# A change to a kernel

A Trainium2 kernel in raw Bass. Each change is traced through the code before it is run; then its result is given, and at the end why.

## The inputs

From the reference program:

~~~python
kernel_name = 'mk_gps_d2_gnn_r32_e562d3'
~~~

The reference program's inputs, by name, type and shape:

~~~text
x: float32 [625, 256]
src: int32 [20000]
dst: int32 [20000]
L0_gnn_W_l: float32 [256, 256]
L0_gnn_W_r: float32 [256, 256]
L0_gnn_att: float32 [4, 64]
L0_gnn_bias: float32 [256]
L0_gnn_gamma: float32 [256]
L0_gnn_beta: float32 [256]
L0_mix_ln1_g: float32 [256]
L0_mix_ln1_b: float32 [256]
L0_mix_Wx: float32 [256, 256]
L0_mix_bx: float32 [256]
L0_mix_Wq: float32 [32, 4]
L0_mix_Wk: float32 [32, 4]
L0_mix_Wv: float32 [32, 32]
L0_mix_Wo: float32 [256, 256]
L0_mix_bo: float32 [256]
L0_mix_ln2_g: float32 [256]
L0_mix_ln2_b: float32 [256]
L0_mix_W1: float32 [256, 1024]
L0_mix_b1: float32 [1024]
L0_mix_W2: float32 [1024, 256]
L0_mix_b2: float32 [256]
L0_ffn_gate_w: float32 [256, 16]
L0_ffn_gate_b: float32 [16]
L0_ffn_w1: float32 [16, 256, 512]
L0_ffn_w2: float32 [16, 256, 512]
L0_ffn_w3: float32 [16, 512, 256]
L1_gnn_Wq: float32 [256, 256]
L1_gnn_bq: float32 [256]
L1_gnn_Wk: float32 [256, 256]
L1_gnn_bk: float32 [256]
L1_gnn_Wv: float32 [256, 256]
L1_gnn_bv: float32 [256]
L1_gnn_Wskip: float32 [256, 256]
L1_gnn_bskip: float32 [256]
L1_gnn_Wgate: float32 [1, 768]
L1_gnn_bgate: float32 [1]
L1_gnn_ln_w: float32 [256]
L1_gnn_ln_b: float32 [256]
L1_gnn_prelu_a: float32 []
L1_mix_kln_weight: float32 [8, 1, 32]
L1_mix_kln_bias: float32 [8, 1, 32]
L1_mix_vln_weight: float32 [8, 1, 32]
L1_mix_vln_bias: float32 [8, 1, 32]
L1_ffn_ln1_w: float32 [256]
L1_ffn_ln2_w: float32 [256]
L1_ffn_wq: float32 [256, 256]
L1_ffn_wk: float32 [128, 256]
L1_ffn_wv: float32 [128, 256]
L1_ffn_wo: float32 [256, 256]
L1_ffn_router_w: float32 [8, 256]
L1_ffn_w1: float32 [8, 682, 256]
L1_ffn_w2: float32 [8, 256, 682]
L1_ffn_w3: float32 [8, 682, 256]
~~~

## The kernel

This version passes the check below. Parts that the changes do not touch are left out, as marked.

~~~python
from contextlib import ExitStack
import numpy as np
import concourse.bass as bass
from concourse import mybir
ALU = mybir.AluOpType
ACT = mybir.ActivationFunctionType
AX = mybir.AxisListType
F32 = mybir.dt.float32
BF16 = mybir.dt.bfloat16
FP16 = mybir.dt.float16
I32 = mybir.dt.int32
U32 = mybir.dt.uint32
N, D, E = 625, 256, 20000
P, T = 125, 5
K2 = D // 128
CHUNKS = [(0, 375, (0, 1, 2)), (375, 250, (3, 4))]
H = 4
HD = D // H
EC = E // P
G = 5
NG = EC // G
NBLK = 8
DH = D // NBLK
KR = 4
FF = 4 * D
# ... lines 26 to 28 left out
BIG = 1e30
OH = N + 1
BANKS = 8
VECS = [["att", "g_bias", "g_gamma", "g_beta", "ln1_g", "ln1_b", "bo", "ln2_g", "ln2_b", "b2"],
        ["bv", "bskip", "wg_skip", "wg_rst", "wg_diff", "ln_w", "ln_b", "kln_w", "kln_b", "vln_w", "vln_b",
         "rms1", "rms2"]]
V_GATEB = len(VECS[0]) * D
V_SIZE0 = V_GATEB + NE0
V_BGATE = len(VECS[1]) * D
V_PRELU = V_BGATE + 1
V_SIZE = V_PRELU + 1
FB_BX, FB_B1, FB_BQ, FB_BK, FB_SIZE = 0, 2, 10, 12, 14
WCOLS = [[("lr", 512), ("wx", 256), ("wo", 256), ("w1", FF), ("gate0", NE0)],
         [("gq", 256), ("gk", 256), ("gvs", 512), ("aq", 256), ("aqr", 256), ("ak", 256), ("akr", 256), ("av", 128),
          ("ao", 256), ("gate1", NE1)]]
WOFF, W_SIZES = {}, []
# ... lines 45 to 54 left out
    def __init__(self, eng, sem, base=0):
        self.eng, self.sem, self.base, self.n = eng, sem, base, 0
    def note(self, ins):
        self.n += 1
        return ins.then_inc(self.sem, 1)
    def fence(self):
        self.eng.wait_ge(self.sem, self.base + self.n)
    def link(self, ins):
        self.note(ins)
        self.fence()
ARENA = 18436
def build(nc, x_in, src_in, dst_in, vec0_in, vec1_in, fb_in, w0_in, w1_in, w2_in, mixw_in, exp0_in, exp1_in,
          exp1r_in, rope_in, out):
    ctx = ExitStack()
    with ctx:
        sems = {}
        def sem(name):
            if name not in sems:
                sems[name] = ctx.enter_context(nc.semaphore(name))
            return sems[name]
        def sb(name, shape, dt=F32):
            return ctx.enter_context(nc.sbuf_tensor(name, shape, dt))
        xl_tab = nc.dram_tensor("xl_tab", [N, D], F32).ap()
        xr_tab = nc.dram_tensor("xr_tab", [N, D], F32).ap()
        pair_scores = nc.dram_tensor("pair_scores", [N * N, H], F32).ap()
# ... lines 80 to 114 left out
        arena = sb("arena", [128, ARENA])
# ... lines 116 to 138 left out
        banks = [ctx.enter_context(nc.psum_tensor(f"bank{b}", [128, 512], F32)) for b in range(BANKS)]
# ... lines 140 to 145 left out
        def V(layer, name):
            i = VECS[layer].index(name) * D
            return vec[:, i:i + D].unsqueeze(1).to_broadcast([P, T, D])
        def Vt(layer, name, width=D):
            i = VECS[layer].index(name) * D
            return vec[:, i:i + width]
        def W(name, k):
            o, c = WOFF[name]
            return wres[:, k, o:o + c]
        def got(eng, name):
            b, n, _ = ticket[name if isinstance(name, tuple) else (name,)]
            eng.wait_ge(full[b], n)
            return banks[b], free[b]
        def read_out(eng, *key):
            last = {}
            for name, (b, _, n) in ticket.items():
                if name[:len(key)] == key:
                    last[b] = max(last.get(b, 0), n)
            assert last, key
            for b, n in last.items():
                eng.wait_ge(free[b], n)
        steps = [(m, h) for m in range(T) for h in range(H)]
        causal_tiles = lambda m: m + 1
        all_tiles = lambda m: T
        def chunks_upto(ns):
            found = []
            for c, (off, w, tiles) in enumerate(CHUNKS):
                tiles = [t for t in tiles if t < ns]
                if tiles:
                    found.append((c, off, len(tiles) * P, tiles))
            return found
        block = ctx.enter_context(nc.Block())
        @block.tensor
        def _(pe):
            def group(name):
                b = ring["at"] % ring["n"]
                ring["at"] += 1
                return bank_for(name, b)
            def bank_for(name, b):
                if uses[b]:
                    pe.wait_ge(free[b], uses[b])
                uses[b] += 1
                fulls[b] += 1
                ticket[name if isinstance(name, tuple) else (name,)] = (b, fulls[b], uses[b])
                return banks[b], full[b]
            def all_free():
                for b in range(BANKS):
                    pe.wait_ge(free[b], uses[b])
            def to_fm(name, src):
                for k in range(K2):
                    for c, (off, w, tiles) in enumerate(CHUNKS):
                        bank, done = group((name, k, c))
                        for t in tiles:
                            mm = pe.transpose(bank[:, t * P - off:t * P - off + P],
                                              src[:, t, k * 128:(k + 1) * 128], ident[0:P, 0:P])
                        mm.then_inc(done, 1)
            def linear_tm(name, f, rhs, width, ks=K2):
                for t in range(T):
                    bank, done = group((name, t))
                    for k in range(ks):
                        mm = pe.matmul(bank[0:P, 0:width], f[:, k, t * P:(t + 1) * P], rhs(k),
                                       start=(k == 0), stop=(k == ks - 1))
                    mm.then_inc(done, 1)
            def linear_fm(name, f, weights, m_tiles, ks=K2):
                for m in range(m_tiles):
                    for c, (off, w, _) in enumerate(CHUNKS):
                        bank, done = group((name, m, c))
                        for k in range(ks):
                            mm = pe.matmul(bank[:, 0:w], W(weights, k)[:, m * 128:(m + 1) * 128],
                                           f[:, k, off:off + w], start=(k == 0), stop=(k == ks - 1))
                        mm.then_inc(done, 1)
# ... lines 217 to 238 left out
                                   start=(k == 0), stop=(k == 1))
                mm.then_inc(done, 1)
            pe.wait_ge(sem("ksoft"), 1)
            bank, done = group("kN")
            for t in range(T):
                mm = pe.transpose(bank[0:P, t * 32:t * 32 + 32], fd[0:32, 0, t * P:(t + 1) * P], ident[0:32, 0:32])
            mm.then_inc(done, 1)
            pe.wait_ge(sem("qsoft"), 1)
            for c, (off, w, tiles) in enumerate(CHUNKS):
                bank, done = group(("qT", c))
                for t in tiles:
                    mm = pe.transpose(bank[0:32, t * P - off:t * P - off + P], te[:, t, 0:32], ident[0:P, 0:P])
                mm.then_inc(done, 1)
            read_out(pe, "kN")
            read_out(pe, "qv")
            bank, done = group("kv")
            for t in range(T):
                mm = pe.matmul(bank[0:32, 0:D], te[:, t, 32:64], td[:, t, :], start=(t == 0), stop=(t == T - 1))
            mm.then_inc(done, 1)
            read_out(pe, "kv")
            read_out(pe, "qT")
            for m in range(K2):
                for c, (off, w, _) in enumerate(CHUNKS):
                    bank, done = group(("qkv", m, c))
                    pe.matmul(bank[:, 0:w], kvbd[:, m * 128:(m + 1) * 128], fd[0:32, 1, off:off + w],
                              start=True, stop=True).then_inc(done, 1)
            read_out(pe, "qkv")
            linear_tm("attn", fb_, lambda k: W("wo", k), D)
            pe.wait_ge(sem("h2"), 1)
            to_fm("h2T", ta)
            read_out(pe, "h2T")
            linear_fm("m1", fb_, "w1", FF // 128)
            read_out(pe, "m1")
            pe.wait_ge(sem("w2_in"), 16)
            linear_tm("m2", mlp, lambda k: w2[:, k, :], D, ks=FF // 128)
            REST = N - 512
            all_free()
            pe.wait_ge(sem("zero16"), 1)
            def zeros(first):
                for m in range(T):
                    pe.matmul(banks[m][0:P, 0:512], zero16[0:1, 0:P], zero16[0:1, 0:512], start=first, stop=not first,
                              skip_group_check=True)
                pe.matmul(banks[5][0:P, 0:4 * REST], zero16[0:1, 0:P], zero16[0:1, 0:4 * REST], start=first,
                          stop=not first, skip_group_check=True)
                return pe.matmul(banks[6][0:P, 0:REST], zero16[0:1, 0:P], zero16[0:1, 0:REST], start=first,
                                 stop=not first, skip_group_check=True)
            zeros(True)
            with pe.Fori(0, NG // 4) as i:
                for b in range(4):
                    s = b % 2
                    pe.wait_ge(sem("onehot"), i * 4 + (b + 1))
                    for j in range(G):
                        for m in range(T):
                            lhsT = oh[:, s, 1, j, m * P:(m + 1) * P]
                            pe.matmul(banks[m][0:P, 0:512], lhsT, oh[:, s, 0, j, 0:512], start=False, stop=False,
                                      skip_group_check=True)
                            rest = banks[5][0:P, m * REST:(m + 1) * REST] if m < 4 else banks[6][0:P, 0:REST]
                            mm = pe.matmul(rest, lhsT, oh[:, s, 0, j, 512:N], start=False, stop=False,
                                           skip_group_check=True)
                    mm.then_inc(sem("onehot_used"), 1)
            zeros(False).then_inc(sem("counted"), 1)
            pe.wait_ge(sem("counts_out"), 1)
            def attend(name, scores, v_rows, tiles_of):
                ring["n"] = 6
                def turn(i):
                    pe.wait_ge(sem(name + "_prob"), i + 1)
                    for c, off, w, tiles in chunks_upto(tiles_of(steps[i][0])):
                        bank, done = group((name, "pT", i, c))
                        for t in tiles:
                            mm = pe.transpose(bank[0:P, t * P - off:t * P - off + P],
                                              prob[:, i % 3, t * P:(t + 1) * P], ident[0:P, 0:P])
                        mm.then_inc(done, 1)
                def sum_v(i):
                    m, h = steps[i]
                    b = 6 + m % 2
                    if h == 0 and uses[b]:
                        pe.wait_ge(free[b], uses[b])
                    read_out(pe, name, "pT", i)
                    for t in range(tiles_of(m)):
                        mm = pe.matmul(banks[b][0:P, h * HD:(h + 1) * HD], probT[:, i % 3, t * P:(t + 1) * P],
                                       v_rows(t, h), start=(t == 0), stop=(t == tiles_of(m) - 1))
                    mm.then_inc(sem(name + "_sum"), 1)
                    if h == H - 1:
                        uses[b] += 1
                        ticket[(name, "agg", m)] = (b, 0, uses[b])
                for i in range(len(steps) + 2):
                    if i < len(steps) and scores:
                        scores(i, *steps[i])
                    if 1 <= i <= len(steps):
                        turn(i - 1)
                    if i >= 2:
                        sum_v(i - 2)
                ring["n"] = BANKS
            attend("l0", None, lambda t, h: xlr[:, t, h * HD:(h + 1) * HD], all_tiles)
            def experts(name, f, n_exp, loads, hts, w_in, w_out):
                all_free()
                units = 2 * len(hts)
                def hidden(e, s):
                    pe.wait_ge(sem(f"{name}_w{s}"), ((e - s) * 8 + 16) * loads)
                    for m, (mo, mw) in enumerate(hts):
                        for c, (off, w, _) in enumerate(CHUNKS):
                            u = m * 2 + c
                            if not (isinstance(e, int) and e == 0 and u < 2):
                                pe.wait_ge(sem(name + "_mul"), e * units + (u - 1))
                            for q in range(2):
                                for k in range(K2):
                                    mm = pe.matmul(banks[2 * c + q][0:mw, 0:w], w_in(s, q, k, mo, mw),
                                                   f[:, k, off:off + w], start=(k == 0), stop=(k == 1))
                            mm.then_inc(sem(name + "_hid"), 1)
                def output(e, s):
                    pe.wait_ge(sem(name + "_mul"), (e + 1) * units)
                    for t in range(T):
                        if t == 0 and not (isinstance(e, int) and e == 0):
                            pe.wait_ge(sem(name + "_acc"), e * T)
                        if t == 4:
                            pe.wait_ge(sem(name + "_acc"), e * T + 1)
                        for m, (mo, mw) in enumerate(hts):
                            mm = pe.matmul(banks[4 + t % 4][0:P, 0:D], hid[0:mw, s, m, t * P:(t + 1) * P],
                                           w_out(s, m), start=(m == 0), stop=(m == len(hts) - 1))
                        mm.then_inc(sem(name + "_out"), 1)
                hidden(0, 0)
                hidden(1, 1)
                output(0, 0)
                with pe.Fori(1, n_exp // 2) as i:
                    hidden(i * 2, 0)
                    output(i * 2 - 1, 1)
                    hidden(i * 2 + 1, 1)
                    output(i * 2, 0)
                output(n_exp - 1, 1)
            pe.wait_ge(sem("xn1"), T)
            to_fm("xnT1", xn)
            read_out(pe, "xnT1")
            linear_tm("gate0", fa, lambda k: W("gate0", k), NE0)
            experts("e0", fa, NE0, 1, HT0,
                    lambda s, q, k, mo, mw: exw[:, s, (q * 2 + k) * HID0 + mo:(q * 2 + k) * HID0 + mo + mw],
                    lambda s, m: exw[:, s, 4 * HID0 + m * D:4 * HID0 + (m + 1) * D])
            pe.wait_ge(sem("e0_acc"), NE0 * T)
            pe.wait_ge(sem("xn2"), T)
            to_fm("xnT2", xn)
            read_out(pe, "xnT2")
            pe.wait_ge(sem("w1_in"), 16)
            linear_fm("gq", fa, "gq", K2)
            linear_fm("gk", fa, "gk", K2)
            linear_tm("gvs", fa, lambda k: W("gvs", k), 2 * D)
            pe.wait_ge(sem("cmix"), 1)
            for k in range(K2):
                bank, done = group(("ckv", k))
                for t in range(T):
                    mm = pe.matmul(bank[:, 0:128], ta[:, t, k * 128:(k + 1) * 128], tb[:, t, k * 128:(k + 1) * 128],
                                   start=(t == 0), stop=(t == T - 1))
                mm.then_inc(done, 1)
            read_out(pe, "ckv")
            for t in range(T):
                bank, done = group(("cout", t))
                for k in range(K2):
                    mm = pe.matmul(bank[0:P, k * 128:(k + 1) * 128], fa[:, k, t * P:(t + 1) * P], ckv[:, k, :],
                                   start=True, stop=True)
                mm.then_inc(done, 1)
            read_out(pe, "gq")
            read_out(pe, "gk")
            read_out(pe, "gvs")
            def l1_scores(i, m, h):
                r, k = (h % 2) * HD, h // 2
                for c, (off, w, _) in enumerate(CHUNKS):
                    bank, done = group(("l1", "s", i, c))
                    pe.matmul(bank[0:P, 0:w], fc[r:r + HD, k, m * P:(m + 1) * P], fb_[r:r + HD, k, off:off + w],
                              start=True, stop=True).then_inc(done, 1)
            attend("l1", l1_scores, lambda t, h: xlr[:, t, h * HD:(h + 1) * HD], all_tiles)
            pe.wait_ge(sem("ah"), 1)
            to_fm("ahT", ta)
            read_out(pe, "ahT")
            for name in ("aq", "aqr", "ak", "akr"):
                linear_fm(name, fa, name, K2)
            linear_tm("av", fa, lambda k: W("av", k), 128)
            pe.wait_ge(sem("roped"), 8)
            read_out(pe, "av")
            def l2_scores(i, m, h):
                r, g = (h % 2) * HD, h // 2
                for c, off, w, _ in chunks_upto(m + 1):
                    bank, done = group(("l2", "s", i, c))
                    pe.matmul(bank[0:P, 0:w], fb_[r:r + HD, g, m * P:(m + 1) * P], fc[r:r + HD, g, off:off + w],
                              start=True, stop=True).then_inc(done, 1)
# ... lines 421 to 433 left out
        def _(dve):
            own = Chain(dve, sem("dve_own"))
            v = nc.vector
            def inverse_root(dst, src, times, plus):
                n = dst.shape[1]
                val, bits, sq = root[:, 0, 0:n], root[:, 1, 0:n], root[:, 2, 0:n]
                own.link(v.tensor_scalar(val, src, times, plus, ALU.mult, ALU.add))
                own.link(v.tensor_scalar(bits.bitcast(I32), val.bitcast(I32), 1, None, ALU.logical_shift_right))
                own.link(v.tensor_scalar(dst.bitcast(I32), bits.bitcast(I32), -1.0, float(0x5F3759DF), ALU.mult,
                                         ALU.add))
                for _ in range(3):
                    own.link(v.tensor_tensor(sq, dst, dst, ALU.mult))
                    own.link(v.scalar_tensor_tensor(sq, sq, -0.5, val, ALU.mult, ALU.mult))
                    own.link(v.scalar_tensor_tensor(dst, sq, 1.5, dst, ALU.add, ALU.mult))
            def layernorm(src, dst, eps, done):
                for t in range(T):
                    own.note(v.bn_stats(stats[:, t, :], src[:, t, :]))
                own.fence()
                for t in range(T):
                    own.note(v.bn_aggr(mv[:, t, :], stats[:, t, :]))
                own.fence()
                inverse_root(rstd[:, :], mv[:, :, 1], 1.0, eps)
                for t in range(T):
                    v.tensor_scalar(dst[:, t, :], src[:, t, :], mv[:, t, 0:1], rstd[:, t:t + 1], ALU.subtract,
                                    ALU.mult).then_inc(done[0], 1)
                dve.wait_ge(done[0], done[1])
            def affine(dst, layer, g, b, done):
                own.link(v.tensor_tensor(dst[:, :, :], dst[:, :, :], V(layer, g), ALU.mult))
                v.tensor_tensor(dst[:, :, :], dst[:, :, :], V(layer, b), ALU.add).then_inc(done, 1)
            def rmsnorm(src, dst, weight, junk, done):
                for t in range(T):
                    own.note(v.tensor_tensor_reduce(junk[:, t, :], src[:, t, :], src[:, t, :], 1.0 / D, 0.0, ALU.mult,
                                                    ALU.add, rsum[:, t:t + 1]))
                own.fence()
                inverse_root(rstd[:, :], rsum[:, :], 1.0, 1e-6)
                for t in range(T):
                    ins = v.scalar_tensor_tensor(dst[:, t, :], src[:, t, :], rstd[:, t:t + 1], Vt(1, weight), ALU.mult,
                                                 ALU.mult)
                ins.then_inc(done, 1)
            def from_fm(name, dst):
                for c, (off, w, _) in enumerate(CHUNKS):
                    bank, freed = got(dve, (name, 1, c))
                    v.tensor_copy(dst[:, 1, off:off + w], bank[:, 0:w]).then_inc(freed, 1)
# ... lines 477 to 518 left out
            def spread(a):
                return a.unsqueeze(3).to_broadcast([P, T, NBLK, KR])
            own.link(v.tensor_reduce(qst, q4, AX.X, ALU.max))
            v.tensor_tensor(q4, q4, spread(qst), ALU.subtract).then_inc(sem("qshift"), 1)
            dve.wait_ge(sem("kexp"), 1)
            own.link(v.reciprocal(kstat[:, 0:1], kstat[:, 2:3]))
            v.tensor_scalar(fd[0:32, 0, :], fd[0:32, 0, :], kstat[:, 0:1], None, ALU.mult).then_inc(sem("ksoft"), 1)
            dve.wait_ge(sem("qexp"), 1)
            own.link(v.tensor_reduce(qst, q4, AX.X, ALU.add))
            own.link(v.reciprocal(qsu, qst))
            v.tensor_tensor(q4, q4, spread(qsu), ALU.mult).then_inc(sem("qsoft"), 1)
            bank, freed = got(dve, "kN")
            v.tensor_copy(te[:, :, 32:64], bank[0:P, 0:160].rearrange("p (t r) -> p t r", t=T))\
                .then_inc(freed, 1)
            for c, (off, w, _) in enumerate(CHUNKS):
                bank, freed = got(dve, ("qT", c))
                v.tensor_copy(fd[0:32, 1, off:off + w], bank[0:32, 0:w]).then_inc(freed, 1)
            bank, freed = got(dve, "kv")
            dve.wait_ge(sem("blocks"), 1)
            v.tensor_tensor(kvbd[:, :], bank[0:32, 0:D], block4[:, :], ALU.mult)\
                .then_inc(freed, 1)
            for c, (off, w, _) in enumerate(CHUNKS):
                bank, freed = got(dve, ("qkv", 1, c))
                v.tensor_copy(fb_[:, 1, off:off + w], bank[:, 0:w]).then_inc(freed, 1)
            for t in range(T):
                bank, freed = got(dve, ("attn", t))
                v.tensor_tensor(tb[:, t, :], bank[0:P, 0:D], tb[:, t, :], ALU.add).then_inc(freed, 1)
            read_out(dve, "attn")
            layernorm(tb, ta, 1e-5, (sem("ln2"), T))
            affine(ta, 0, "ln2_g", "ln2_b", sem("h2"))
            own.link(v.tensor_tensor(tb[:, :, :], tb[:, :, :], V(0, "b2"), ALU.add))
            from_fm("h2T", fb_)
            for t in range(T):
                bank, freed = got(dve, ("m2", t))
                v.tensor_tensor(tb[:, t, :], bank[0:P, 0:D], tb[:, t, :], ALU.add).then_inc(freed, 1)
            read_out(dve, "m2")
            def copy_indices(g, b):
                for w, a in enumerate((srci, dsti, celli)):
                    ins = v.tensor_copy(idx_ring[:, b % 4, w, :], a[:, bass.ds(g * G, G)])
                ins.then_inc(sem("indices"), 1)
            def edge_group(g, b, ch):
                s = b % 2
                static = isinstance(g, int)
                if not (static and g < 2):
                    dve.wait_ge(sem("onehot_used"), g - 1)
                for j in range(G):
                    for w, a in enumerate((srcf, dstf)):
                        ins = v.tensor_scalar(oh[:, s, w, j, :], iota_n[:, :], a[:, bass.ds(g * G + j, 1)], None,
                                              ALU.is_equal)
                ins.then_inc(sem("onehot"), 1)
                dve.wait_ge(sem(f"gathered{s}"), (g - s) * (G * 16) + 2 * G * 16)
                zl, zr = gat[:, s, 0, :], gat[:, s, 1, :]
                ch.link(v.tensor_tensor(zl, zl, zr, ALU.add))
                ch.link(v.scalar_tensor_tensor(zr, zl, 0.2, zl, ALU.mult, ALU.max))
                ch.link(v.tensor_tensor(zl.rearrange("p (g c) -> p g c", g=G), zr.rearrange("p (g c) -> p g c", g=G),
                                        Vt(0, "att").unsqueeze(1).to_broadcast([P, G, D]), ALU.mult))
                if not (static and g < 2):
                    dve.wait_ge(sem("scattered"), (g - 1) * (G * 16))
                v.tensor_reduce(sc_ring[:, s, :, :].rearrange("p g h -> p (g h)"),
                                zl.rearrange("p (a c) -> p a c", c=HD), AX.X, ALU.add).then_inc(sem("scored"), 1)
                if not (static and g + 2 >= NG):
                    copy_indices(g + 2, b + 2)
            dve.wait_ge(sem("iotas"), 2)
            copy_indices(0, 0)
            copy_indices(1, 1)
            ch = Chain(dve, sem("edge_own"))
            for b in range(4):
                edge_group(b, b, ch)
            per = ch.n
            with dve.Fori(1, NG // 4 - 1) as i:
                ch = Chain(dve, sem("edge_own"), i * per)
                for b in range(4):
                    edge_group(i * 4 + b, b, ch)
            ch = Chain(dve, sem("edge_own"), (NG // 4 - 1) * per)
            for b in range(4):
                edge_group(NG - 4 + b, b, ch)
            REST = N - 512
            dve.wait_ge(sem("counted"), 1)
            dve.wait_ge(sem("zeros_out"), T * 16)
            for m in range(T):
                own.note(v.tensor_copy(cnt[:, m, 0:512], banks[m][0:P, :]))
            own.note(v.tensor_copy(cnt[:, 0:4, 512:N], banks[5][0:P, 0:4 * REST].rearrange("p (m n) -> p m n", m=4)))
            v.tensor_copy(cnt[:, 4, 512:N], banks[6][0:P, 0:REST]).then_inc(sem("counts_out"), 1)
            own.fence()
            dve.wait_ge(sem("counts_out"), 1)
            own.link(v.tensor_scalar(nmask[:, :, :], cnt[:, :, :], 0.0, -BIG, ALU.is_equal, ALU.mult))
            def attend(name, take_scores, tiles_of, weigh, guard, dst):
                def maxima(i):
                    m, h = steps[i]
                    take_scores(i, m, h)
                    v.tensor_scalar(rneg[:, i:i + 1], rmx[:, i:i + 1], -1.0, None, ALU.mult)\
                        .then_inc(sem(name + "_max"), 1)
                def weights(i):
                    if not weigh:
                        return
                    m, h = steps[i]
                    dve.wait_ge(sem(name + "_exp"), i + 1)
                    if i >= 3:
                        read_out(dve, name, "pT", i - 3)
                    v.tensor_tensor_reduce(prob[:, i % 3, :], expd[:, i % 3, :], cnt[:, m, :], 1.0, 0.0, ALU.mult,
                                           ALU.add, rden[:, i:i + 1]).then_inc(sem(name + "_prob"), 1)
                def normalize(m):
                    cols = slice(m * H, (m + 1) * H)
                    dve.wait_ge(sem(name + "_prob"), (m + 1) * H)
                    own.link(guard(rrec[:, cols], rden[:, cols]))
                    own.link(v.reciprocal(rrec[:, cols], rrec[:, cols]))
                    dve.wait_ge(sem(name + "_sum"), (m + 1) * H)
                    b = 6 + m % 2
                    v.tensor_tensor(dst[:, m, :].rearrange("p (h c) -> p h c", h=H),
                                    banks[b][0:P, 0:D].rearrange("p (h c) -> p h c", h=H),
                                    rrec[:, cols].unsqueeze(2).to_broadcast([P, H, HD]), ALU.mult)\
                        .then_inc(free[b], 1)
                n = len(steps)
                for i in range(n + 1):
                    if i < n:
                        maxima(i)
                    if i >= 1:
                        weights(i - 1)
                    if i >= 6 and (i - 6) % H == 0:
                        normalize((i - 6) // H)
                normalize(T - 1)
                read_out(dve, name, "agg")
            def l0_take(i, m, h):
                dve.wait_ge(sem(f"sdense{m % 2}"), 16 * (m // 2 + 1))
                v.tensor_tensor_reduce(masked[:, i % 3, :], sdense[:, m % 2, :, h], nmask[:, m, :], 1.0, -3e38,
                                       ALU.add, ALU.max, rmx[:, i:i + 1]).then_inc(sem("l0_taken"), 1)
                dve.wait_ge(sem("l0_taken"), i + 1)
            def from_banks(name, mask, scale, tiles_of):
                def take(i, m, h):
                    parts = chunks_upto(tiles_of(m))
                    for c, off, w, _ in parts:
                        bank, freed = got(dve, (name, "s", i, c))
                        v.tensor_tensor_reduce(
                            masked[:, i % 3, off:off + w], bank[0:P, 0:w], mask(m, off, w), scale, -3e38,
                            ALU.add, ALU.max, (rmx if c == 0 else rmx_a)[:, i:i + 1]).then_inc(freed, 1)
                    read_out(dve, name, "s", i)
                    if len(parts) == 2:
                        own.link(v.tensor_tensor(rmx[:, i:i + 1], rmx[:, i:i + 1], rmx_a[:, i:i + 1], ALU.max))
                return take
            attend("l0", l0_take, all_tiles, True,
                   lambda o, a: v.tensor_scalar(o, a, 1e-16, None, ALU.add), te)
            own.link(v.tensor_tensor(te[:, :, :], te[:, :, :], V(0, "g_bias"), ALU.add))
            v.tensor_scalar(tc[:, :, :], te[:, :, :], 0.0, None, ALU.min).then_inc(sem("elu_min"), 1)
            dve.wait_ge(sem("elu_exp"), 1)
            own.link(v.scalar_tensor_tensor(te[:, :, :], te[:, :, :], 0.0, tc[:, :, :], ALU.max, ALU.add))
            own.link(v.scalar_tensor_tensor(te[:, :, :], te[:, :, :], -1.0, xn[:, :, :], ALU.add, ALU.add))
            layernorm(te, ta, 1e-5, (sem("ln_g0"), T))
            affine(ta, 0, "g_gamma", "g_beta", sem("g0"))
            dve.wait_ge(sem("g0"), 1)
            own.link(v.tensor_tensor(x[:, :, :], x[:, :, :], ta[:, :, :], ALU.add))
            own.link(v.tensor_tensor(x[:, :, :], x[:, :, :], tb[:, :, :], ALU.add))
            def route(name, ne, bias, eps, out_disp):
                for t in range(T):
                    bank, freed = got(dve, (name, t))
                    if bias is None:
                        ins = v.tensor_copy(lg[:, t, 0:ne], bank[0:P, 0:ne])
                    else:
                        ins = v.tensor_tensor(lg[:, t, 0:ne], bank[0:P, 0:ne], bias, ALU.add)
                    ins.then_inc(freed, 1)
                read_out(dve, name)
                wide = lambda a: a[:, :].unsqueeze(2).to_broadcast([P, T, ne])
                own.link(v.tensor_reduce(rmax[:, :], lg[:, :, 0:ne], AX.X, ALU.max))
                v.tensor_tensor(lg[:, :, 0:ne], lg[:, :, 0:ne], wide(rmax), ALU.subtract).then_inc(sem(name + "_sh"), 1)
                dve.wait_ge(sem(name + "_exp"), 1)
                own.link(v.tensor_reduce(rsum[:, :], pr[:, :, 0:ne], AX.X, ALU.add))
                own.link(v.reciprocal(rinv[:, :], rsum[:, :]))
                own.link(v.tensor_tensor(pr[:, :, 0:ne], pr[:, :, 0:ne], wide(rinv), ALU.mult))
                for t in range(T):
                    own.note(v.max(top8[:, t, :], pr[:, t, 0:ne]))
                own.fence()
                for t in range(T):
                    own.note(v.max_index(topi[:, t, :], top8[:, t, :], pr[:, t, 0:ne]))
                own.note(v.tensor_tensor(rsum[:, :], top8[:, :, 0], top8[:, :, 1], ALU.add))
                own.fence()
                own.note(v.tensor_copy(topf[:, :, :], topi[:, :, :]))
                own.link(v.tensor_scalar(rsum[:, :], rsum[:, :], eps, None, ALU.add))
                own.link(v.reciprocal(rinv[:, :], rsum[:, :]))
                own.link(v.tensor_tensor(wtop[:, :, :], top8[:, :, 0:2],
                                         rinv[:, :].unsqueeze(2).to_broadcast([P, T, 2]), ALU.mult))
                for t in range(T):
                    for j, d in enumerate((out_disp, disp2)):
                        own.note(v.tensor_scalar(d[:, t, 0:ne], iota_e[:, 0:ne], topf[:, t, j:j + 1],
                                                 wtop[:, t, j:j + 1], ALU.is_equal, ALU.mult))
                own.fence()
                own.link(v.tensor_tensor(out_disp[:, :, 0:ne], out_disp[:, :, 0:ne], disp2[:, :, 0:ne], ALU.add))
            def experts(name, n_exp, hts):
                units = 2 * len(hts)
                def multiply(e, s):
                    if not (isinstance(e, int) and e < 2):
                        dve.wait_ge(sem(name + "_out"), (e - 1) * T)
                    for m, (mo, mw) in enumerate(hts):
                        for c, (off, w, _) in enumerate(CHUNKS):
                            dve.wait_ge(sem(name + "_silu"), e * units + (m * 2 + c + 1))
                            v.tensor_tensor(hid[0:mw, s, m, off:off + w], banks[2 * c + 1][0:mw, 0:w],
                                            silu[0:mw, c, 0:w], ALU.mult).then_inc(sem(name + "_mul"), 1)
                def accumulate(e):
                    for t in range(T):
                        dve.wait_ge(sem(name + "_out"), e * T + (t + 1))
                        if not (isinstance(e, int) and e == 0):
                            dve.wait_ge(sem(name + "_acc"), (e - 1) * T + (t + 1))
                        v.scalar_tensor_tensor(x[:, t, :], banks[4 + t % 4][0:P, 0:D], disp[:, t, bass.ds(e, 1)],
                                               x[:, t, :], ALU.mult, ALU.add).then_inc(sem(name + "_acc"), 1)
                multiply(0, 0)
                multiply(1, 1)
                accumulate(0)
                with dve.Fori(1, n_exp // 2) as i:
                    multiply(i * 2, 0)
                    accumulate(i * 2 - 1)
                    multiply(i * 2 + 1, 1)
                    accumulate(i * 2)
                accumulate(n_exp - 1)
                dve.wait_ge(sem(name + "_acc"), n_exp * T)
# ... lines 731 to 790 left out
            own.link(v.tensor_tensor(x[:, :, :], x[:, :, :], ta[:, :, :], ALU.add))
            read_out(dve, "cout")
            own.link(v.tensor_tensor(x[:, :, :], x[:, :, :], tc[:, :, :], ALU.add))
            layernorm(x, xn, 1e-5, (sem("xn3"), T))
            rmsnorm(xn, ta, "rms1", tb, sem("ah"))
            from_fm("ahT", fa)
            dve.wait_ge(sem("rope_in"), 16)
            for name, f in (("aq", fb_), ("ak", fc)):
                for m in range(K2):
                    for c, (off, w, _) in enumerate(CHUNKS):
                        bank, freed = got(dve, (name, m, c))
                        v.tensor_tensor(f[:, m, off:off + w], bank[:, 0:w], rope[:, 0, off:off + w],
                                        ALU.mult).then_inc(freed, 1)
                read_out(dve, name)
                for m in range(K2):
                    for c, (off, w, _) in enumerate(CHUNKS):
                        bank, freed = got(dve, (name + "r", m, c))
                        v.tensor_tensor(fd[:, m, off:off + w], bank[:, 0:w], rope[:, 1, off:off + w],
                                        ALU.mult).then_inc(freed, 1)
                        read_out(dve, name + "r", m, c)
                        v.tensor_tensor(f[:, m, off:off + w], f[:, m, off:off + w], fd[:, m, off:off + w], ALU.add)\
                            .then_inc(sem("roped"), 1)
            for t in range(T):
                bank, freed = got(dve, ("av", t))
                v.tensor_copy(td[:, t, 0:128], bank[0:P, 0:128]).then_inc(freed, 1)
            attend("l2", from_banks("l2", lambda m, off, w: lower[:, (T - 1 - m) * P + off:(T - 1 - m) * P + off + w],
                                    HD ** -0.5, causal_tiles),
                   causal_tiles, False, lambda o, a: v.tensor_copy(o, a), te)
            from_fm("yT", fa)
            for t in range(T):
                bank, freed = got(dve, ("ao", t))
                v.tensor_tensor(tb[:, t, :], bank[0:P, 0:D], xn[:, t, :], ALU.add).then_inc(freed, 1)
            read_out(dve, "ao")
            rmsnorm(tb, ta, "rms2", td, sem("flat"))
            own.link(v.tensor_tensor(x[:, :, :], x[:, :, :], tb[:, :, :], ALU.add))
            from_fm("flatT", fa)
            route("gate1", NE1, None, 1e-9, disp)
            experts("e1", NE1, HT1)
        @block.scalar
        def _(act):
            a = nc.scalar
            def from_fm(name, dst):
                for c, (off, w, _) in enumerate(CHUNKS):
                    bank, freed = got(act, (name, 0, c))
                    a.activation(dst[:, 0, off:off + w], bank[:, 0:w], ACT.Copy).then_inc(freed, 1)
            def biased(name, f, bias, func=ACT.Identity, tiles=(0,)):
                for m in tiles:
                    for c, (off, w, _) in enumerate(CHUNKS):
                        bank, freed = got(act, (name, m, c))
                        a.activation(f[:, m, off:off + w], bank[:, 0:w], func, bias=fbias[:, bias + m:bias + m + 1])\
                            .then_inc(freed, 1)
            from_fm("xnT0", fa)
            from_fm("mixhT", fb_)
            act.wait_ge(sem("fb_in"), 16)
            biased("xm", fc, FB_BX)
            act.wait_ge(sem("kmax"), 1)
            a.activation(fd[0:32, 0, :], fd[0:32, 0, :], ACT.Exp, bias=kstat[:, 1:2], accum_out=kstat[:, 2:3])\
                .then_inc(sem("kexp"), 1)
            act.wait_ge(sem("qshift"), 1)
            a.activation(te[:, :, 0:32], te[:, :, 0:32], ACT.Exp).then_inc(sem("qexp"), 1)
            for c, (off, w, _) in enumerate(CHUNKS):
                bank, freed = got(act, ("qkv", 0, c))
                a.activation(fb_[:, 0, off:off + w], bank[:, 0:w], ACT.Copy).then_inc(freed, 1)
            from_fm("h2T", fb_)
            biased("m1", mlp, FB_B1, ACT.Gelu, range(FF // 128))
            def attend(name, tiles_of, weigh):
                def exponentials(i):
                    w = tiles_of(steps[i][0]) * P
                    act.wait_ge(sem(name + "_max"), i + 1)
                    if weigh:
                        if i >= 3:
                            act.wait_ge(sem(name + "_prob"), i - 2)
                        a.activation(expd[:, i % 3, 0:w], masked[:, i % 3, 0:w], ACT.Exp, bias=rneg[:, i:i + 1])\
                            .then_inc(sem(name + "_exp"), 1)
                    else:
                        if i >= 3:
                            read_out(act, name, "pT", i - 3)
                        a.activation(prob[:, i % 3, 0:w], masked[:, i % 3, 0:w], ACT.Exp, bias=rneg[:, i:i + 1],
                                     accum_out=rden[:, i:i + 1]).then_inc(sem(name + "_prob"), 1)
                def turned_out(i):
                    if i >= 3:
                        act.wait_ge(sem(name + "_sum"), i - 2)
                    for c, off, w, _ in chunks_upto(tiles_of(steps[i][0])):
                        bank, freed = got(act, (name, "pT", i, c))
                        a.activation(probT[:, i % 3, off:off + w], bank[0:P, 0:w], ACT.Copy).then_inc(freed, 1)
                for i in range(len(steps) + 1):
                    if i < len(steps):
                        exponentials(i)
                    if i >= 1:
                        turned_out(i - 1)
            def shares(name, ne):
                act.wait_ge(sem(name + "_sh"), 1)
                a.activation(pr[:, :, 0:ne], lg[:, :, 0:ne], ACT.Exp).then_inc(sem(name + "_exp"), 1)
            def experts(name, n_exp, hts):
                units = 2 * len(hts)
                def units_of(e):
                    for m, (mo, mw) in enumerate(hts):
                        for c, (off, w, _) in enumerate(CHUNKS):
                            u = m * 2 + c
                            act.wait_ge(sem(name + "_hid"), e * units + (u + 1))
                            if not (isinstance(e, int) and e == 0 and u < 2):
                                act.wait_ge(sem(name + "_mul"), e * units + (u - 1))
                            a.activation(silu[0:mw, c, 0:w], banks[2 * c][0:mw, 0:w], ACT.Silu)\
                                .then_inc(sem(name + "_silu"), 1)
                units_of(0)
                with act.Fori(1, n_exp) as e:
                    units_of(e)
            attend("l0", all_tiles, True)
            act.wait_ge(sem("elu_min"), 1)
            a.activation(tc[:, :, :], tc[:, :, :], ACT.Exp).then_inc(sem("elu_exp"), 1)
            from_fm("xnT1", fa)
            shares("gate0", NE0)
            experts("e0", NE0, HT0)
            from_fm("xnT2", fa)
            biased("gq", fb_, FB_BQ)
            biased("gk", fc, FB_BK)
            attend("l1", all_tiles, True)
            act.wait_ge(sem("glogit"), 1)
            a.activation(gate[:, :], gate[:, :], ACT.Sigmoid, bias=vec[:, V_BGATE:V_BGATE + 1])\
                .then_inc(sem("gated"), 1)
            from_fm("ahT", fa)
            attend("l2", causal_tiles, False)
            from_fm("yT", fa)
            from_fm("flatT", fa)
            shares("gate1", NE1)
            experts("e1", NE1, HT1)
        @block.gpsimd
        def _(pool):
            p = nc.gpsimd
            own = Chain(pool, sem("pool_own"))
            own.note(p.memset(ident[:, :], 0.0))
            own.note(p.memset(lower[:, :], 0.0))
            own.note(p.memset(block4[:, :], 1.0))
            own.note(p.memset(block32[:, :], 0.0))
            own.fence()
            p.affine_select(out=ident[:, :], in_=ident[:, :], compare_op=ALU.not_equal, fill=1.0, base=0,
                            pattern=[[-1, 128]], channel_multiplier=1).then_inc(sem("ident"), 2)
            p.iota(iota_n[:, :], pattern=[[1, OH]], base=0, channel_multiplier=0,
                   allow_small_or_imprecise_dtypes=True).then_inc(sem("iotas"), 1)
            p.iota(iota_e[:, :], pattern=[[1, NE0]], base=0, channel_multiplier=0,
                   allow_small_or_imprecise_dtypes=True).then_inc(sem("iotas"), 1)
            own.note(p.affine_select(out=lower[:, :], in_=lower[:, :], compare_op=ALU.is_ge, fill=-BIG,
                                     base=(T - 1) * P, pattern=[[-1, N]], channel_multiplier=1))
            b4 = block4[:, :].rearrange("p (b c) -> p b c", b=NBLK)
            own.link(p.affine_select(out=b4, in_=b4, compare_op=ALU.is_ge, fill=0.0, base=0,
                                     pattern=[[-KR, NBLK], [0, DH]], channel_multiplier=1))
            own.link(p.affine_select(out=b4, in_=b4, compare_op=ALU.is_ge, fill=0.0, base=KR - 1,
                                     pattern=[[KR, NBLK], [0, DH]], channel_multiplier=-1))
            for q in range(4):
                ins = p.memset(block32[32 * q:32 * q + 32, 32 * q:32 * q + 32], 1.0)
            ins.then_inc(sem("blocks"), 1)
            def gather(g, b, j):
                for w, tab in enumerate((xl_tab, xr_tab)):
                    p.indirect_dma_start(
                        out=gat[:, b % 2, w, j * D:(j + 1) * D], out_offset=None, in_=tab,
                        in_offset=bass.IndirectOffsetOnAxis(ap=idx_ring[:, b % 4, w, j:j + 1], axis=0))\
                        .then_inc(sem(f"gathered{b % 2}"), 16)
            def scatter(g, b, j):
                if not (isinstance(g, int) and g == 0 and j == 0):
                    pool.wait_ge(sem("scattered"), g * (G * 16) + j * 16)
                    pool.sem_inc(sem("pool_turn"), 1)
                p.indirect_dma_start(
                    out=pair_scores, in_=sc_ring[:, b % 2, j, :], in_offset=None,
                    out_offset=bass.IndirectOffsetOnAxis(ap=idx_ring[:, b % 4, 2, j:j + 1], axis=0))\
                    .then_inc(sem("scattered"), 16)
            def turn(g, b):
                pool.wait_ge(sem("indices"), g + 1)
                pool.wait_ge(sem("scored"), g - 1)
                pool.sem_inc(sem("pool_turn"), 1)
                for j in range(G):
                    gather(g, b, j)
                    scatter(g - 2, b - 2, j)
            pool.wait_ge(sem("tables"), 32)
            pool.wait_ge(sem("zeros_out"), 16 * T)
            for g in range(2):
                pool.wait_ge(sem("indices"), g + 1)
                for j in range(G):
                    gather(g, g, j)
            turn(2, 2)
            turn(3, 3)
            with pool.Fori(1, NG // 4) as i:
                for b in range(4):
                    turn(i * 4 + b, b)
            for g in (NG - 2, NG - 1):
                pool.wait_ge(sem("scored"), g + 1)
# ... lines 976 to 979 left out
        def _(sp):
# ... lines 981 to 1009 left out
            def expert_weights(name, n_exp, main, rest):
                def load(e, s):
                    sp.dma_start(exw[:, s, 0:main.shape[2]], main[bass.ds(e, 1)].rearrange("e p n -> (e p) n"))\
                        .then_inc(sem(f"{name}_w{s}"), 16)
                    if rest is not None:
                        sp.dma_start(exw_r[:, s, :], rest[bass.ds(e, 1)].rearrange("e p n -> (e p) n"))\
                            .then_inc(sem(f"{name}_w{s}"), 16)
# ... lines 1017 to 1035 left out
def kernel(**inputs):
# ... lines 1037 to 1039 left out
    def halves(*ws):
        w = np.concatenate(ws, axis=-1)
        return w.reshape(K2, 128, w.shape[-1]).transpose(1, 0, 2)
    def columns(v):
        return v.reshape(-1, 128).T
# ... lines 1045 to 1058 left out
    rope = np.stack([np.tile(np.cos(emb).T, (2, 1)), np.tile((np.sin(emb) * sign).T, (2, 1))], axis=1)
    def expert(win, wgate, wout):
        n_exp, _, hidden = win.shape
        main = hidden // 128 * 128
        parts = [win.reshape(n_exp, K2, 128, hidden).transpose(0, 2, 1, 3).reshape(n_exp, 128, -1),
                 wgate.reshape(n_exp, K2, 128, hidden).transpose(0, 2, 1, 3).reshape(n_exp, 128, -1),
                 wout[:, :main].reshape(n_exp, -1, 128, D).transpose(0, 2, 1, 3).reshape(n_exp, 128, -1)]
        return np.concatenate(parts, axis=2), wout[:, main:]
# ... lines 1067 to 1089 left out
    for name, v in arrays.items():
        v = np.ascontiguousarray(v)
        in_map[f"in_{name}"] = v
        args.append(nc.dram_tensor(f"in_{name}", v.shape, mybir.dt.from_np(v.dtype), kind="ExternalInput").ap())
    args.append(nc.dram_tensor("out_x", (N, D), F32, kind="ExternalOutput").ap())
# ... lines 1095 to 1097 left out
~~~

## The check

Each version is built for the chip and then run in the instruction-level simulator with its race detector on. The run must end, and the outputs must be finite and agree with the reference within bounds. A version can fail by a data race, a semaphore race, a deadlock, NaN or inf, wrong values, a read of memory that it has not written, or a refusal by the build. The simulator fills memory that was never written with NaN and refuses most reads of bytes that still belong to an earlier tile.

## Change 1, to the kernel above

~~~diff
--- before.py
+++ after.py
@@ -321,13 +321,15 @@
                     if h == H - 1:
                         uses[b] += 1
                         ticket[(name, "agg", m)] = (b, 0, uses[b])
-                for i in range(len(steps) + 2):
-                    if i < len(steps) and scores:
-                        scores(i, *steps[i])
-                    if 1 <= i <= len(steps):
-                        turn(i - 1)
-                    if i >= 2:
-                        sum_v(i - 2)
+                if scores:
+                    scores(0, *steps[0])
+                for i in range(len(steps) + 3):
+                    if i + 1 < len(steps) and scores:
+                        scores(i + 1, *steps[i + 1])
+                    if 2 <= i < len(steps) + 2:
+                        turn(i - 2)
+                    if i >= 3:
+                        sum_v(i - 3)
                 ring["n"] = BANKS
             attend("l0", None, lambda t, h: xlr[:, t, h * HD:(h + 1) * HD], all_tiles)
             def experts(name, f, n_exp, loads, hts, w_in, w_out):
@@ -629,13 +631,13 @@
                                     rrec[:, cols].unsqueeze(2).to_broadcast([P, H, HD]), ALU.mult)\
                         .then_inc(free[b], 1)
                 n = len(steps)
-                for i in range(n + 1):
+                for i in range(n + 2):
                     if i < n:
                         maxima(i)
-                    if i >= 1:
-                        weights(i - 1)
-                    if i >= 6 and (i - 6) % H == 0:
-                        normalize((i - 6) // H)
+                    if i >= 2:
+                        weights(i - 2)
+                    if i >= 7 and (i - 7) % H == 0:
+                        normalize((i - 7) // H)
                 normalize(T - 1)
                 read_out(dve, name, "agg")
             def l0_take(i, m, h):
@@ -873,11 +875,11 @@
                     for c, off, w, _ in chunks_upto(tiles_of(steps[i][0])):
                         bank, freed = got(act, (name, "pT", i, c))
                         a.activation(probT[:, i % 3, off:off + w], bank[0:P, 0:w], ACT.Copy).then_inc(freed, 1)
-                for i in range(len(steps) + 1):
+                for i in range(len(steps) + 2):
                     if i < len(steps):
                         exponentials(i)
-                    if i >= 1:
-                        turned_out(i - 1)
+                    if i >= 2:
+                        turned_out(i - 2)
             def shares(name, ne):
                 act.wait_ge(sem(name + "_sh"), 1)
                 a.activation(pr[:, :, 0:ne], lg[:, :, 0:ne], ACT.Exp).then_inc(sem(name + "_exp"), 1)
~~~

### Trace

1. The diff, in order.
   - Tensor `attend`: `scores(0)` moves ahead of the loop. Trip i then issues `scores(i+1)`, `turn(i-2)` and `sum_v(i-3)`, over 23 trips. It touches the ring of banks 0-5, banks 6/7, `prob`, `probT` and `free`.
   - Vector `attend`: trip i does `maxima(i)`, `weights(i-2)` and `normalize((i-7)//H)`, over 22 trips. It touches `masked`, `expd`, `prob`, `rden` and banks 6/7.
   - Scalar `attend`: trip i does `exponentials(i)` and `turned_out(i-2)`, over 22 trips. It touches `masked`, `expd`, `prob`, `probT` and `free`.
   - All three serve l0 (no scores), l1 (weighed) and l2 (causal, not weighed).

2. Are all steps covered? There are 20 steps. Tensor `turn` runs for i=2..21, giving 0..19. `sum_v` runs for 3..22, giving 0..19. Scores are 0, then 1..19. Vector `weights` runs for 2..21, giving 0..19. `normalize` fires at i=7, 11, 15, 19 for m=0..3, and `normalize(4)` follows the loop. `turned_out` covers 0..19. The counts agree.

3. Does the ring of six lock up in l1? With offset 0: s0 takes 0,1; s1 takes 2,3; s2 takes 4,5; trip 2 gives s3 0,1 and p0 2,3; trip 3 gives s4 4,5 and p1 0,1; trip 4 gives s5 2,3 and p2 4,5.
   - p1 needs s3 freed, which `maxima(3)` does. That waits for nothing later than `weights(0)` on its queue.
   - p2 needs `maxima(4)`, which stands behind `weights(1)`.
   - s5 needs p0 freed by `turned_out(0)` on Scalar trip 2, behind `exponentials(2)`, which needs `maxima(2)`.
   In general `turn(k)` needs `maxima(k+2)`, and that needs only `weights(k-1)` before it. There is no cycle.

4. Does `normalize` lock? `normalize(0)` on Vector trip 7 waits for `_sum` ≥ 4, that is `sum_v(3)` on Tensor trip 6. Ahead of it stands `turn(4)`, needing prob 5 from `weights(4)` on Vector trip 6 and a bank freed by `maxima(6)`. Both precede trip 7's `normalize`. The last in-loop case, trip 19, needs `sum_v(15)` on Tensor trip 18. Ahead of it `turn(16)` needs `weights(16)` from Vector trip 18. The order holds.

5. Banks 6/7: `sum_v(8)` on trip 11 waits `free[6]` for m=0, given by `normalize(0)` on Vector trip 7. That is well before it is needed, and the wait stays in `if h == 0 and uses[b]`.

6. Slots of `expd`, `prob` and `probT` in l0/l1.
   - `exponentials(i)` waits `_prob` ≥ i-2, so `weights(i-3)` has read `expd`. It is on Vector trip i-1, which does not need `exponentials(i)`.
   - `weights(i)` keeps `read_out(dve, name, "pT", i - 3)`, so the transposes of that `prob` slot have ended.
   - `turned_out(i)` waits `_sum` ≥ i-2, so `sum_v(i-3)` has read `probT`.
   All three guards name their step by number and survive the shift.

7. Slots of `masked` in l0/l1: `maxima(i)` overwrites the slot that `exponentials(i-3)` read. No wait names that slot; the cover is `weights` on the previous trip. On trip i-1 it is now `weights(i-3)`, which waits `_exp` ≥ i-2, so exponential i-3 has ended. For i=3, `weights(0)` on trip 2 waits `_exp` ≥ 1. The margin has shrunk to exactly zero, yet it is enough.

8. Slots of `masked` in l2: `weights` returns at once under `if not weigh: return`, so that cover does not exist. What orders `maxima(i)` after `exponentials(i-3)`? `from_banks` waits for the full bank of `("l2","s",i,c)`, so the only indirect path is what Tensor waited for before `scores(i)`.
   - Before the change, `scores(3)` on trip 3 followed `turn(1)`, which waited `l2_prob` ≥ 2. That covered exponentials 0 and 1.
   - Now `scores(i)` is on trip i-1. Before it stand `turn(i-4)` (prob ≥ i-3, covering only up to i-4) and `sum_v(i-5)`.

9. Does `sum_v(i-5)` close it in the middle? It does `read_out` of pT i-5, freed by `turned_out(i-5)` on Scalar trip i-3, behind `exponentials(i-3)`. The Trainium skill calls ScalarE's queue strict FIFO, and the kernel relies on the last instruction of a run to signal for earlier ones. For i=10 this is `turned_out(5)` on Scalar trip 7, behind `exponentials(7)`. From i=5 on, the path exists.

10. First trips of l2. Steps 0..3 all have m=0, one chunk and 125 columns. Tensor issues: s0; trip 0 s1; trip 1 s2; trip 2 s3, then `turn(0)`. Before s3 there is no `turn` and no `sum_v`. Could bank reuse supply an order? s0..s3 take four different ring banks out of six, so their `free` waits concern uses before l2. They say nothing of `exponentials(0)`.

11. Vector on those trips: `maxima(0)` to `maxima(3)` need only s0..s3, and their own `read_out(dve, name, "s", i)`. `normalize` first runs on trip 7. Nothing on Vector waits for Scalar before `maxima(3)`. It writes `masked[:, 0, 0:125]`, while `exponentials(0)` reads `masked[:, 0, 0:125]` after `l2_max` ≥ 1 only. Write after read on the same bytes has no semaphore between.

12. Step 4 has the same gap: `scores(4)` on trip 3 follows `turn(0)`, giving prob ≥ 1, while slot 1 needs `exponentials(1)`. Its ring place is the sixth after s0, s1, s2, s3 and p0, so it reuses no l2 bank. Here too the order is missing.

13. Other l2 buffers: `exponentials(i)` does `read_out(act, "l2", "pT", i - 3)`, and `turned_out(i-3)` stands on Scalar trip i-1, so it neither hangs nor overwrites `prob` early. At the change from one chunk to two, s12 takes two banks and p12b reuses an s14 bank, which `maxima(14)` frees without waiting for any turn. `free` counts stay ordered, since the Tensor queue waits for the old use before the next.

14. The reload of `sdense` for l0 lies in left-out lines. The printed `l0_taken` increments keep their order and values, so nothing there is counted as a fault.

15. Weighing: no cycle was found, no new operand appears, and l0 and l1 close exactly on `_exp` ≥ i-2. In l2 the unordered overwrite of `masked` slot 0 by `maxima(3)` against the read in `exponentials(0)` exists in the program on every schedule, and the race detector should report it. Stale or overwritten scores giving wrong values would be its consequence, ranked behind. The forecast is a data race in SBUF.

Verdict before the run: it fails with a data race (chance of passing: 6 in 100).

### Result

The version failed with a data race.

~~~text
RaceCondition: Single-core race (core 0)
WRITE(arena) without proper synchronization with prior op READ(arena) which is Activation instruction #290, but this WRITE is only synchronized with Activation instructions through #289.
Prior Instruction I-5699 : ACT Activation wait:S[l2_max]>=1 out=[dt.float32@arena_set+8750:[[18436, 125], [1, 125]], dt.float32@rden_set:[[20, 125], [1, 1]]] in=[dt.float32@arena_set+5000:[[18436, 125], [1, 125]], dt.float32@rneg_set:[[20, 125], [1, 1]], 1, 0] func=ActivationFunctionType.Exp  update:S[l2_prob]++1
Current Instruction I-4657 : DVE TENSOR_TENSOR_REDUCE_ADD_MAX wait:S[full3]>=37 out=[dt.float32@arena_set+5000:[[18436, 125], [1, 125]], dt.float32@rmx_set+3:[[20, 125], [1, 1]]] in=[dt.float32@bank3_set:[[512, 125], [1, 125]], dt.float32@lower_set+500:[[625, 125], [1, 125]], -300000000000000000000000000000000000000, 0.125] isa_opcode=174 verify=True op_name=TENSOR_TENSOR_REDUCE_ADD_MAX rd1_en=True subdim=0 shape=CustomDveShape.TTSS imm2=0.0 row=1 perf_max=0 stateful=False 
~~~

## Why change 1 failed

Another version passed the same check. Against the failing version:

~~~diff
--- before.py
+++ after.py
@@ -607,6 +607,8 @@
             def attend(name, take_scores, tiles_of, weigh, guard, dst):
                 def maxima(i):
                     m, h = steps[i]
+                    if not weigh and i >= 3:
+                        dve.wait_ge(sem(name + "_prob"), i - 2)
                     take_scores(i, m, h)
                     v.tensor_scalar(rneg[:, i:i + 1], rmx[:, i:i + 1], -1.0, None, ALU.mult)\
                         .then_inc(sem(name + "_max"), 1)
~~~

The pair is `maxima(3)` on Vector against `exponentials(0)` on Scalar, both in l2. The writer has `rmx_set+3` and waits only `S[full3]>=37`. The reader writes column 0 of `rden` after `S[l2_max]>=1`. Both touch 125 columns at `arena_set+5000`, which is `masked[:, 0, 0:125]`, because 3 % 3 = 0.

In l2 `weights` returns at `if not weigh: return`, so Vector has no `_exp` wait. For `maxima(3)` the slot was protected only through Tensor. In the passing kernel `scores(3)` followed `turn(1)`, which waited `l2_prob` ≥ 2, and `maxima(3)` waited for the full bank of those scores. After the change Tensor issues `scores(0)` to `scores(3)` before `turn(0)`, so that full bank implies no exponential at all. The message agrees: the write is synchronized through #289, and the read is #290.

The added `dve.wait_ge(sem(name + "_prob"), i - 2)` under `if not weigh and i >= 3` waits for the increment made by `exponentials(i-3)`, the last reader of the slot. That cures the race. `exponentials(0)` does not need `maxima(3)`, so no cycle arises.

The rule is that a slot's overwrite must be ordered after its last read by another engine. The Trainium skill's architecture page says engines synchronize only through semaphores and calls unsynced access to the same memory a real hazard. A chip is therefore exposed too, with wrong l2 weights possible (not run).

The trace in hindsight. Steps 8, 10 and 11 decided it. They found the missing l2 cover, the four early scores and the exact pair that the message names.

Step 8's "the only indirect path" is false: `normalize` also waits on `l2_prob`, first on trip 7 for ≥ 4. That is too late for `maxima(3)`, and too low by itself for `maxima(8)`, which needs 6. The same `normalize(0)` also waits `l2_sum` ≥ 4, and through `turned_out(3)`, behind `exponentials(5)` on Scalar, that wait does reach it.

Step 3's "needs only `weights(k-1)` before it" is false where `normalize` stands between: `maxima(8)`, for example, is also behind `normalize(0)`. Step 4 shows that this wait closes no cycle.

Step 13's `maxima(14)` "frees without waiting for any turn" is false. It stands behind `normalize(1)`, which waits `l2_sum` ≥ 8, and `scores(14)` follows `turn(10)`. Both precede `turn(12)`, so no cycle results.

Step 12's second gap, `maxima(4)` against `exponentials(1)`, is real in the code (not run alone). The passing version closes it with `l2_prob` ≥ 2. Step 14 set aside left-out lines.

To carry over. When a pipeline shared by several callers is deepened, check each ring slot's overwrite against its last reader in every mode, above all where a flag such as `weigh` skips a wait, and in the first trips before the later stages have begun to wait.
